# A change to a kernel

A Trainium2 kernel in raw Bass. Each change is traced through the code before it is run; then its result is given, and at the end why.

## The inputs

From the reference program:

~~~python
kernel_name = 'mk_recurrent_d1_jaxref_r8_84aeb4'
_drawn_inputs = setup_inputs
def setup_inputs(seed: int=0):
    np.random.seed(seed)
    _w = jnp.asarray
    def _L0_attn_setup():
        import jax, jax.numpy as jnp
        import numpy as np
        H = 512
        D = 1024
        N = 16
        K = 4
        R = 32
        BATCH = 1
        L = 256
        EPS = 1e-06
        def _rmsnorm(x, w):
            return x * jax.lax.rsqrt(jnp.mean(x * x, axis=-1, keepdims=True) + EPS) * w
        key = jax.random.key(seed)
        ks = jax.random.split(key, 10)
        s = 0.02
        return {'hidden_states': jax.random.normal(ks[0], (BATCH, L, H), jnp.float32), 'W_in': jax.random.normal(ks[1], (2 * D, H), jnp.float32) * s, 'conv_w': jax.random.normal(ks[2], (D, K), jnp.float32) * s, 'conv_b': jax.random.normal(ks[3], (D,), jnp.float32) * s, 'Wx': jax.random.normal(ks[4], (R + 2 * N, D), jnp.float32) * s, 'dt_ln_w': jnp.ones((R,), jnp.float32), 'b_ln_w': jnp.ones((N,), jnp.float32), 'c_ln_w': jnp.ones((N,), jnp.float32), 'Wdt': jax.random.normal(ks[5], (D, R), jnp.float32) * s, 'dt_bias': jax.random.normal(ks[6], (D,), jnp.float32) * s, 'A': -jnp.exp(jax.random.normal(ks[7], (D, N), jnp.float32) * 0.5), 'D_param': jnp.ones((D,), jnp.float32), 'W_out': jax.random.normal(ks[8], (H, D), jnp.float32) * s}
    _L0_attn_in = _L0_attn_setup()
    def _L0_ffn_setup():
        import jax, jax.numpy as jnp
        import numpy as np
        HIDDEN = 512
        INTER = 1376
        key = jax.random.key(seed)
        k0, k1, k2, k3 = jax.random.split(key, 4)
        scale_h = 1.0 / np.sqrt(HIDDEN)
        scale_i = 1.0 / np.sqrt(INTER)
        return {'x': jax.random.normal(k0, (4, 32, HIDDEN), dtype=jnp.float32), 'w_gate': jax.random.normal(k1, (INTER, HIDDEN), dtype=jnp.float32) * scale_h, 'w_up': jax.random.normal(k2, (INTER, HIDDEN), dtype=jnp.float32) * scale_h, 'w_down': jax.random.normal(k3, (HIDDEN, INTER), dtype=jnp.float32) * scale_i}
    _L0_ffn_in = _L0_ffn_setup()
    _d = {'L0_attn_hidden_states': _L0_attn_in['hidden_states'], 'L0_attn_W_in': _L0_attn_in['W_in'], 'L0_attn_conv_w': _L0_attn_in['conv_w'], 'L0_attn_conv_b': _L0_attn_in['conv_b'], 'L0_attn_Wx': _L0_attn_in['Wx'], 'L0_attn_dt_ln_w': _L0_attn_in['dt_ln_w'], 'L0_attn_b_ln_w': _L0_attn_in['b_ln_w'], 'L0_attn_c_ln_w': _L0_attn_in['c_ln_w'], 'L0_attn_Wdt': _L0_attn_in['Wdt'], 'L0_attn_dt_bias': _L0_attn_in['dt_bias'], 'L0_attn_A': _L0_attn_in['A'], 'L0_attn_D_param': _L0_attn_in['D_param'], 'L0_attn_W_out': _L0_attn_in['W_out'], 'L0_ffn_w_gate': _L0_ffn_in['w_gate'], 'L0_ffn_w_up': _L0_ffn_in['w_up'], 'L0_ffn_w_down': _L0_ffn_in['w_down']}
    _x0 = _d['L0_attn_hidden_states']
    _d['L0_attn_hidden_states'] = jax.random.normal(jax.random.fold_in(jax.random.key(seed), 1), (4, 512, 512), dtype=_x0.dtype)
    del _x0
    return _d
def setup_inputs(seed=0):
    import zlib
    import numpy as np
    out = dict(_drawn_inputs(seed))
    spreads = {'L0_attn_dt_ln_w': (1.0, 0.2),
     'L0_attn_b_ln_w': (1.0, 0.2),
     'L0_attn_c_ln_w': (1.0, 0.2),
     'L0_attn_D_param': (1.0, 0.2)}
    factors = {}
    for name, (base, spread) in spreads.items():
        noise = np.random.default_rng([zlib.crc32(name.encode()), seed]).standard_normal(out[name].shape)
        drawn = base * np.exp(spread * noise) if base else spread * noise
        out[name] = jnp.asarray(drawn.astype(out[name].dtype))
    for name, factor in factors.items():
        out[name] = (out[name] * factor).astype(out[name].dtype)
    return out
~~~

## The kernel

This version passes the check below. Parts that the changes do not touch are left out, as marked.

~~~python
import numpy as np
import concourse.bass as bass
from concourse import mybir
from concourse.alu_op_type import AluOpType as ALU
from contextlib import ExitStack
NB, T, H, D, N, R, KC, I = 4, 512, 512, 1024, 16, 32, 4, 1376
P = 128
KH, KD, KI, TC = H // P, D // P, -(-I // P), T // P
HF = 2
JH = KD // HF
JQ = 2
QH = JH // JQ
UNITS = N * HF
F = R + 2 * N
LN_EPS, RMS_EPS = 1e-5, 1e-6
# ... lines 16 to 21 stand in the diff
SPLITS = E_DOWN - E_GATE
AT_OUT, AT_GATE, AT_FFN = 0, KD // 2, KD
AT_XT = AT_FFN + KI
AT_U = AT_XT + 1
AT_DOWN = AT_U + KD // 2
AT_SSM, AT_DTT = AT_DOWN + 3, UNITS - 1
AT_LN = AT_FFN + 2
ENTRY_AT = ([(AT_OUT + e, E_OUT + e) for e in range(KD // 2)] + [(AT_GATE + e, E_GATE + e) for e in range(KD // 2)]
            + [(AT_FFN + e, E_FFN + e) for e in range(KI)] + [(AT_U + e, E_U + e) for e in range(KD // 2)]
            + [(AT_DOWN + e, E_DOWN + e) for e in range(ENTRIES - E_DOWN)])
SPLIT_AT = {**{AT_GATE + e: E_GATE + e for e in range(KD // 2 + KI)}, **{AT_U + e - (e < HI_RING): E_U + e for e in range(KD // 2)}}
def build(nc, x, w_ring, w_x, w_dt, conv_w, conv_b, a_par, d_par, ln_w, ident_d, out):
# ... lines 34 to 38 left out
    with ctx:
# ... lines 40 to 45 left out
        wx = sb("wx", [P, KD, F])
        wdt = sb("wdt", [G, D])
        cw = sb("cw", [P, KD, KC])
# ... lines 49 to 51 left out
        lnw = sb("lnw", [P, F])
        ident = sb("ident", [P, P])
        half = sb("half", [P, 3 * TC])
        ring = sb("ring", [P, W_RING, 2, H])
        w_hi = sb("w_hi", [P, HI_RING, 2, H], fp32r)
        w_lo = sb("w_lo", [P, HI_RING, 2, H], fp32r)
        x_hi = sb("x_hi", [P, KH, T], fp32r)
        x_lo = sb("x_lo", [P, KH, T], fp32r)
        un = sb("un", [P, KD, T])
        u = sb("u", [P, KD, T])
        delta = sb("delta", [P, KD, T])
        v = sb("v", [P, KD, T])
        sgate = sb("sgate", [P, KD, T])
        ssm = sb("ssm", [P, TC, F])
        nrm = sb("nrm", [P, TC, FN])
        cs = sb("cs", [P, TC, N])
        dtB = sb("dtB", [G + N, T])
# ... lines 69 to 71 left out
        h = sb("h", [P, 2, JH, T])
        yT = sb("yT", [P, TC, D])
        gffn = sb("gffn", [P, TC, H])
        S = sb("S", [P, KI, T])
        stats = sb("stats", [P, TC, 6])
        mv = sb("mv", [P, 3, TC])
        rstd = sb("rstd", [P, 2, TC])
        ms = sb("ms", [P, 3, TC, 3])
        xt = un[:, 0:TC, :]
        xres = S[:, 0:TC, :]
        o = S[:, TC:2 * TC, :]
        log_r = [S[:, TC + r, :] for r in range(LOG_RING)]
        pj = [ps(f"pj{i}") for i in range(4)]
        aux = [ps(f"aux{i}") for i in range(2)]
        hT = [ps(f"hT{i}") for i in range(2)]
        xT_bank = [aux[0], aux[1], pj[2], pj[3]]
# ... lines 88 to 93 stand in the diff
        half_done = sem("half_done")
        w_in = [sem(f"w_in{r}") for r in range(W_RING)]
        x_in = sem("x_in")
        ln_stat = sem("ln_stat")
        ln_aggr = sem("ln_aggr")
        ln_var = sem("ln_var")
        ln_rstd = sem("ln_rstd")
        xn_done = sem("xn_done")
        xT_ps = sem("xT_ps")
        xh_done = sem("xh_done")
        xT_done = sem("xT_done")
# ... lines 105 to 108 left out
        tap_done = sem("tap_done")
        th_done = sem("th_done")
        th1_done = sem("th1_done")
        u_done = sem("u_done")
        ssm_ps = sem("ssm_ps")
        sq_done = sem("sq_done")
# ... lines 115 to 125 left out
        sp_done = sem("sp_done")
        del_done = sem("del_done")
# ... lines 128 to 136 left out
        sg_done = sem("sg_done")
# ... lines 138 to 149 left out
        og_done = sem("og_done")
        o_done = sem("o_done")
        xr_in = sem("xr_in")
        out_dma = sem("out_dma")
        consts = [(wx, w_x), (wdt, w_dt), (cw, conv_w), (cb, conv_b), (apar, a_par), (dpar, d_par), (ident, ident_d)]
        N_CONST = 16 * (len(consts) + 1)
        SU = UNITS * QH
        def loaded(b, k, no_u=False):
            a_seq = len(range(k % W_RING, ENTRIES, W_RING))
            u_seq = len([e for e in range(E_U, E_DOWN) if e % W_RING == k % W_RING])
            return 16 * (b * a_seq + k // W_RING + 1 - (u_seq if no_u else 0))
        def split(b, k):
            return KD // 2 + b * SPLITS + k - E_GATE + 1
        def wait_used(eng, b, k, first):
            if k < E_GATE and first or E_GATE <= k < E_DOWN:
# ... lines 165 to 169 left out
        def sequences(eng, body):
            body(0, True, False)
            with eng.Fori(1, NB - 1) as b:
                body(b, False, False)
            body(NB - 1, False, True)
# ... lines 175 to 178 left out
        def _(sp):
            def load(k, source):
                sp.dma_start(ring[:, k % W_RING], w_ring[source]).then_inc(w_in[k % W_RING], 16)
            def b_rows(c):
                sp.wait_ge(dtT_done, c + 1)
                sp.dma_start(b_dram, dtB[G:G + N, :]).then_inc(b_out, 16)
# ... lines 185 to 188 left out
            for dst, src in consts:
                sp.dma_start(dst[:], src).then_inc(const_in, 16)
            sp.dma_start(lnw[:, :], ln_w.partition_broadcast(P)).then_inc(const_in, 16)
            for e in range(KD // 2):
                if e >= W_RING:
                    sp.wait_ge(lo_done, e - W_RING + 1)
                load(e, E_U + e)
            b_rows(0)
            def sequence(b, first, last):
                entry_at = dict(ENTRY_AT)
                for i in range(UNITS):
                    k = entry_at.get(i)
                    if k is not None and not (last and E_U <= k < E_DOWN) and not (first and k + W_RING < E_GATE):
                        nxt = k + W_RING
                        while last and E_U <= nxt < E_DOWN:
                            nxt += W_RING
                        if nxt < ENTRIES:
                            wait_used(sp, b, k, first)
# ... lines 207 to 211 left out
                for k in range(ENTRIES - W_RING, ENTRIES):
                    wait_used(sp, b, k, first)
                    load(k % W_RING, E_OUT + k % W_RING)
                sp.dma_start(xres, rows(x, b)).then_inc(xr_in, 16)
                if not last:
                    b_rows(b + 1)
            sequences(sp, sequence)
            for k in range(W_RING, N_OUT):
                wait_used(sp, NB, k - W_RING, False)
                load(k, E_OUT + k)
            sp.wait_ge(o_done, NB * TC)
            sp.dma_start(rows(out, NB - 1), o).then_inc(out_dma, 16)
            sp.wait_ge(out_dma, NB * 16)
        @block.scalar
        def _(act):
# ... lines 227 to 229 left out
            def round_x(c):
                for k in range(KH):
                    act.wait_ge(xT_ps, c * KH + k + 1)
                    nc.scalar.copy(x_hi[:, k, :], xT_bank[k][:, :]).then_inc(xh_done, 1)
            def round_w(slot, k):
                nc.scalar.copy(w_hi[:, (k - E_GATE) % HI_RING], ring[:, slot]).then_inc(hi_done, 1)
            def round_entry(b, k):
                act.wait_ge(w_in[k % W_RING], loaded(b, k))
                before = k - HI_RING
# ... lines 239 to 242 left out
                elif before < E_U:
                    act.wait_ge(fu_ps, b * KI + before - E_FFN + 1)
                else:
                    act.wait_ge(u_ps, (b + 1) * KD + 2 * (before - E_U + 1))
                round_w(k % W_RING, k)
            def round_first(e):
                act.wait_ge(w_in[e % W_RING], 16 * (e // W_RING + 1))
                if e >= HI_RING:
                    act.wait_ge(u_ps, 2 * (e - HI_RING + 1))
                round_w(e % W_RING, E_U + e)
            def first_tap(c, j):
                act.wait_ge(u_ps, c * KD + j + 1)
                nc.scalar.activation(un[:, j, :], u_bank[j][:, :], ACT.Identity, bias=cb[:, j:j + 1],
                                     scale=cw[:, j, KC - 1:KC]).then_inc(tap0_done, 1)
            def conv_tanh(c, j):
                act.wait_ge(tap_done, (c * KD + j + 1) * (KC - 1))
                if j >= TC:
                    act.wait_ge(u_done, c * KD + j - TC + 1)
                nc.scalar.activation(gffn[:, j % TC, :], un[:, j, :], ACT.Tanh).then_inc(th_done, 1)
            def conv_plus1(c, j):
                act.wait_ge(th_done, c * KD + j + 1)
# ... lines 264 to 273 stand in the diff
                    act.wait_ge(dBu_done, c * SU)
                nc.scalar.copy(dtB[:, :], aux[1][0:G + N, :]).then_inc(dtT_done, 1)
# ... lines 276 to 292 stand in the diff
            round_x(0)
            for j in range(KD + 1):
                if j < KD:
                    first_tap(0, j)
                    if j % 2 == 1 and j // 2 + HI_RING < KD // 2:
# ... lines 298 to 304 stand in the diff
                    n, hf, s = i // HF, i % HF, i * QH + q
                    if n == 0:
                        act.wait_ge(del_done, b * KD + hf * JH + (q + 1) * JQ)
                    if s >= S_RING:
                        act.wait_ge(scan_done, b * SU + s - S_RING + 1)
                    for e in range(JQ):
                        j = hf * JH + q * JQ + e
                        done = nc.scalar.activation(dA[:, s % S_RING, e, 1:T], delta[:, j, 1:T], ACT.Exp,
# ... lines 313 to 329 stand in the diff
                    if 0 <= e < KD // 2:
                        for j in (2 * e, 2 * e + 1):
                            act.wait_ge(gt_ps, b * KD + j + 1)
                            nc.scalar.activation(sgate[:, j, :], gate_bank[j][:, :], ACT.Tanh, scale=0.5).then_inc(gtt_done, 1)
                    t = i - AT_FFN - 2
                    if 0 <= t < KI:
                        act.wait_ge(fg_ps, b * KI + t + 1)
                        if t >= TC:
                            act.wait_ge(fs_done, b * KI + t - TC + 1)
                        nc.scalar.activation(gffn[:, t % TC, :], pj[2 * t % 4][:, :], ACT.Tanh, scale=0.5).then_inc(fth_done, 1)
                    e = i - AT_U - 4
                    if 0 <= e < KD // 2 and not last:
# ... lines 342 to 345 left out
                        for j in (2 * e, 2 * e + 1):
                            conv_plus1(b + 1, j)
                    e = i - AT_U - 2
                    if 0 <= e < KD // 2 and not last:
                        for j in (2 * e, 2 * e + 1):
                            first_tap(b + 1, j)
                    if i == AT_SSM + 3 and not last:
                        squares(b + 1)
                    if i == UNITS - 1:
                        act.wait_ge(fs_done, (b + 1) * KI)
                        if not last:
                            act.wait_ge(u_done, (b + 2) * KD)
                        act.wait_ge(dn_used, (b + 1) * N_DOWN)
                        for c in range(TC):
                            nc.scalar.activation(gffn[:, c, :], pj[c][:, :], ACT.Tanh, scale=0.5).then_inc(gth_done, 1)
                for i in range(UNITS):
# ... lines 362 to 369 left out
                    if i in SPLIT_AT and not (last and SPLIT_AT[i] >= E_U):
                        round_entry(b, SPLIT_AT[i])
                    if i == AT_XT + 1 and not last:
                        round_x(b + 1)
                if not last:
# ... lines 375 to 377 left out
        def _(pool):
            pool.wait_ge(init_done, 4)
            def power_ln(c):
                pool.wait_ge(ln_var, c + 1)
                nc.gpsimd.tensor_tensor(rstd[:, 1, :], rstd[:, 0, :], half[:, 0:TC], ALU.pow).then_inc(ln_rstd, 1)
            def power_rms(c):
                pool.wait_ge(mse_done, (c + 1) * 2)
                nc.gpsimd.tensor_tensor(ms[:, 2].rearrange("p c g -> p (c g)"), ms[:, 1].rearrange("p c g -> p (c g)"),
                                        half[:, :], ALU.pow).then_inc(rms_done, 1)
            def rest_w(slot, k, count):
                pool.wait_ge(hi_done, count)
                nc.gpsimd.tensor_tensor(w_lo[:, (k - E_GATE) % HI_RING], ring[:, slot], w_hi[:, (k - E_GATE) % HI_RING].bitcast(fp32),
                                        ALU.subtract).then_inc(lo_done, 1)
            def times_gate(b, first_j, end_j):
# ... lines 392 to 402 stand in the diff
                    n, hf = i // HF, i % HF
                    if i == AT_LN + TC + 2 and not last:
                        power_ln(b + 1)
                    if hf == 0:
                        pool.wait_ge(b_in[n % B_RING], b * 16 * (N // B_RING) + 16 * (n // B_RING + 1))
                    for q in range(QH):
                        s = i * QH + q
                        j = hf * JH + q * JQ
                        if n == 0:
                            pool.wait_ge(v_done, b * (KD // JQ) + j // JQ + 1)
                        if s >= S_RING:
                            pool.wait_ge(scan_done, b * SU + s - S_RING + 1)
                        nc.gpsimd.tensor_tensor(dBu[:, s % S_RING, :, :], v[:, j:j + JQ, :],
                                                bb[:, n % B_RING, :].unsqueeze(1).to_broadcast([P, JQ, T]),
                                                ALU.mult).then_inc(dBu_done, 1)
                    if i in SPLIT_AT and not (last and SPLIT_AT[i] >= E_U):
                        k = SPLIT_AT[i]
                        rest_w(k % W_RING, k, split(b, k))
# ... lines 421 to 428 stand in the diff
                    power_rms(b + 1)
                times_gate(b, 0, 2)
            sequences(pool, sequence)
            times_gate(NB - 1, 2, KD)
        @block.vector
        def _(dve):
            nc.vector.memset(half[:, :], -0.5).then_inc(init_done, 1)
            nc.vector.memset(nrm[:, :, R:G], 1.0).then_inc(init_done, 1)
            for e in range(JQ):
                nc.vector.memset(dA[:, :, e, 0:1], 0.0).then_inc(init_done, 1)
            def ln_stats(c, t):
# ... lines 440 to 442 left out
            def ln_variance(c):
                dve.wait_ge(ln_stat, (c + 1) * TC)
                nc.vector.tensor_tensor(mv[:, 0, :], stats[:, :, 1], stats[:, :, 4], ALU.add).then_inc(ln_aggr, 1)
                nc.vector.tensor_tensor(mv[:, 1, :], stats[:, :, 1], stats[:, :, 4], ALU.subtract).then_inc(ln_aggr, 1)
                nc.vector.tensor_tensor(mv[:, 2, :], stats[:, :, 2], stats[:, :, 5], ALU.add).then_inc(ln_aggr, 1)
                dve.wait_ge(ln_aggr, c * 6 + 3)
                nc.vector.tensor_scalar(mv[:, 0, :], mv[:, 0, :], 0.5, None, ALU.mult).then_inc(ln_aggr, 1)
                nc.vector.tensor_tensor(mv[:, 1, :], mv[:, 1, :], mv[:, 1, :], ALU.mult).then_inc(ln_aggr, 1)
                nc.vector.tensor_scalar(mv[:, 2, :], mv[:, 2, :], 1.0 / H, LN_EPS, ALU.mult, ALU.add).then_inc(ln_aggr, 1)
                dve.wait_ge(ln_aggr, c * 6 + 6)
                nc.vector.scalar_tensor_tensor(out=rstd[:, 0, :], in0=mv[:, 1, :], scalar=0.25, in1=mv[:, 2, :],
                                               op0=ALU.mult, op1=ALU.add).then_inc(ln_var, 1)
            def ln_apply(c, t):
                if t == 0:
# ... lines 457 to 464 stand in the diff
            def taps(c, j):
                acc = un[:, j, :]
                for k in range(1, KC):
                    if k == 1:
                        dve.wait_ge(tap0_done, c * KD + j + 1)
                    else:
                        dve.wait_ge(tap_done, (c * KD + j) * (KC - 1) + k - 1)
# ... lines 472 to 483 stand in the diff
                dve.wait_ge(ms_done, (c + 1) * 2)
                nc.vector.tensor_scalar(ms[:, 1, :, 0:1], ms[:, 0, :, 0:1], 1.0 / R, RMS_EPS, ALU.mult, ALU.add).then_inc(mse_done, 1)
                nc.vector.tensor_scalar(ms[:, 1, :, 1:3], ms[:, 0, :, 1:3], 1.0 / N, RMS_EPS, ALU.mult, ALU.add).then_inc(mse_done, 1)
            def rms_apply(c):
                dve.wait_ge(rms_done, c + 1)
                nc.vector.tensor_tensor(ssm[:, :, 0:R], ssm[:, :, 0:R], ms[:, 2, :, 0:1].to_broadcast([P, TC, R]),
                                        ALU.mult).then_inc(nm_done, 1)
                bc = ssm[:, :, R:F].rearrange("p c (g n) -> p c g n", n=N)
                nc.vector.tensor_tensor(bc, bc, ms[:, 2, :, 1:3].unsqueeze(3).to_broadcast([P, TC, 2, N]),
                                        ALU.mult).then_inc(nm_done, 1)
                dve.wait_ge(nm_done, (c + 1) * 2)
                w = lnw[:, :].unsqueeze(1)
                nc.vector.tensor_tensor(nrm[:, :, 0:R], ssm[:, :, 0:R], w[:, :, 0:R].to_broadcast([P, TC, R]),
                                        ALU.mult).then_inc(nrm_done, 1)
                nc.vector.tensor_tensor(nrm[:, :, G:FN], ssm[:, :, R:F], w[:, :, R:F].to_broadcast([P, TC, 2 * N]),
                                        ALU.mult).then_inc(nrm_done, 1)
            def hand_c(c):
# ... lines 501 to 509 stand in the diff
                nc.vector.tensor_tensor(v[:, j:j + JQ, :], delta[:, j:j + JQ, :], un[:, j:j + JQ, :],
                                        ALU.mult).then_inc(v_done, 1)
            def times_g(b, part):
                if part == 0:
                    dve.wait_ge(out_used, (b + 1) * N_OUT)
# ... lines 515 to 526 stand in the diff
            dve.wait_ge(const_in, N_CONST)
            nc.vector.tensor_scalar(cw[:, :, :], cw[:, :, :], 0.5, None, ALU.mult).then_inc(half_done, 1)
# ... lines 529 to 541 stand in the diff
            for j in range(JH):
                step_size(0, j)
                if j % JQ == JQ - 1:
                    inputs(0, j // JQ)
            def sequence(b, first, last):
                def add_state(i, c):
                    n, hf = i // HF, i % HF
                    y = yT[:, c, hf * JH * P:(hf + 1) * JH * P]
                    cn = cs[:, c, n:n + 1]
                    dve.wait_ge(hT_ps, b * UNITS * TC + i * TC + c + 1)
                    if n == 0:
                        dve.wait_ge(cs_done, b + 1)
                        nc.vector.tensor_scalar(y, hT[c % 2][:, :], cn, None, ALU.mult).then_inc(y_done, 1)
                    else:
                        dve.wait_ge(y_done, b * UNITS * TC + (i - HF) * TC + c + 1)
                        nc.vector.scalar_tensor_tensor(out=y, in0=hT[c % 2][:, :], scalar=cn, in1=y,
                                                       op0=ALU.mult, op1=ALU.add).then_inc(y_done, 1)
                def ffn_tile(t, part):
                    if part == 0:
                        if t == 0 and not first:
                            dve.wait_ge(o_done, b * TC)
                        if t == TC and not first:
                            dve.wait_ge(out_dma, b * 16)
                        dve.wait_ge(fth_done, b * KI + t + 1)
                        nc.vector.scalar_tensor_tensor(out=S[:, t, :], in0=gffn[:, t % TC, :], scalar=1.0, in1=pj[2 * t % 4][:, :],
                                                       op0=ALU.add, op1=ALU.mult).then_inc(fs_done, 1)
                    else:
                        dve.wait_ge(fu_ps, b * KI + t + 1)
                        dve.wait_ge(fs_done, b * KI + t + 1)
                        nc.vector.scalar_tensor_tensor(out=S[:, t, :], in0=S[:, t, :], scalar=0.5, in1=pj[(2 * t + 1) % 4][:, :],
                                                       op0=ALU.mult, op1=ALU.mult).then_inc(f_done, 1)
# ... lines 573 to 580 stand in the diff
                        dve.wait_ge(gtt_done, b * KD + j + 1)
                        nc.vector.scalar_tensor_tensor(out=sgate[:, j, :], in0=sgate[:, j, :], scalar=1.0,
                                                       in1=gate_bank[j][:, :], op0=ALU.add, op1=ALU.mult).then_inc(sg_done, 1)
                    t = i - AT_FFN - 2
                    if 0 <= t < KI:
                        ffn_tile(t, part)
                    if not last:
                        if 0 <= i - AT_LN < TC and part == 1:
                            ln_stats(b + 1, i - AT_LN)
                        if i == AT_LN + TC and part == 1:
# ... lines 591 to 598 stand in the diff
                        if i == AT_SSM + 3 and part == 0:
                            rms_squares(b + 1)
                        if i == AT_SSM + 4 and part == 0:
                            rms_apply(b + 1)
                    if i == UNITS - 1:
                        for c in range(part * TC // 2, (part + 1) * TC // 2):
                            dve.wait_ge(gth_done, b * TC + c + 1)
                            nc.vector.scalar_tensor_tensor(out=gffn[:, c, :], in0=gffn[:, c, :], scalar=1.0, in1=pj[c][:, :],
                                                           op0=ALU.add, op1=ALU.mult).then_inc(g_done, 1)
                for i in range(UNITS):
                    for q in range(QH):
# ... lines 610 to 614 left out
                        nc.vector.tensor_tensor_scan(
# ... lines 616 to 618 left out
                            0.0, ALU.mult, ALU.add).then_inc(scan_done, 1)
                        if i == 0 and q == QH - 1:
                            for j in range(JH, KD):
# ... lines 622 to 630 left out
                if not last:
                    dve.wait_ge(y_done, (b + 1) * UNITS * TC)
                    hand_c(b + 1)
                dve.wait_ge(ud_done, (b + 1) * KD)
                for j in range(KD):
                    dve.wait_ge(yb_ps, b * KD + j + 1)
                    nc.vector.tensor_tensor(u[:, j, :], u[:, j, :], yb_bank[j % 4][:, :], ALU.add).then_inc(yu_done, 1)
                    if j in (1, 3) and not last:
                        for t in (j - 1, j):
                            step_size(b + 1, t)
                        inputs(b + 1, j // JQ)
# ... lines 642 to 648 stand in the diff
            def transpose_x(c, k):
                if k == 0:
                    pe.wait_ge(xn_done, (c + 1) * TC)
                for t in range(TC):
                    done = nc.tensor.transpose(xT_bank[k][:, t * P:(t + 1) * P], xt[:, t, k * P:(k + 1) * P], ident[:, :])
                done.then_inc(xT_ps, 1)
            def from_x(bank, k, part, ready):
                hi, lo = w_hi[:, (k - E_GATE) % HI_RING, part], w_lo[:, (k - E_GATE) % HI_RING, part]
                products = [(w, xs, kk) for w, xs in ((lo, x_hi), (hi, x_lo), (hi, x_hi)) for kk in range(KH)]
                for p, (w, xs, kk) in enumerate(products):
# ... lines 659 to 672 stand in the diff
                    done = nc.tensor.matmul(aux[1][0:G + N, t * P:(t + 1) * P], nrm[:, t, 0:G + N], ident[:, :],
                                            start=True, stop=True)
                done.then_inc(dtT_ps, 1)
            def to_delta(c, j):
                if j == 0:
                    pe.wait_ge(dtT_done, c + 1)
                if j >= 4:
                    pe.wait_ge(del_done, c * KD + j - 3)
                nc.tensor.matmul(pj[j % 4][:, :], wdt[:, j * P:(j + 1) * P], dtB[0:G, :],
                                 start=True, stop=True).then_inc(z_ps, 1)
            for k in range(KH):
                transpose_x(0, k)
            pe.wait_ge(xT_done, KH)
            for j in range(KD):
                if j % 2 == 0:
                    pe.wait_ge(lo_done, j // 2 + 1)
# ... lines 689 to 696 stand in the diff
                to_delta(0, j)
            def out_part(b, e, part, end=False):
                j = 2 * e + part
                if part == 0:
                    pe.wait_ge(w_in[e % W_RING], loaded(b, E_OUT + e, end))
                pe.wait_ge(yg_done, (b - 1) * KD + j + 1)
                for c in range(TC):
                    done = nc.tensor.matmul(pj[c][:, :], u[:, j, c * P:(c + 1) * P], ring[:, e % W_RING, part, :],
                                            start=(j == 0), stop=(j == KD - 1))
                if part == 1:
                    done.then_inc(out_used, 1)
            def sequence(b, first, last):
                def weights(k):
                    if k < E_DOWN:
                        pe.wait_ge(lo_done, split(b, k))
                    else:
                        pe.wait_ge(w_in[k % W_RING], loaded(b, k, last))
                def job(i, part):
                    e = i - AT_OUT
                    if 0 <= e < N_OUT and not first:
                        if e == 0 and part == 0:
                            pe.wait_ge(del_done, (b + 1) * KD)
                        out_part(b, e, part)
                    e = i - AT_GATE
                    if 0 <= e < KD // 2:
# ... lines 722 to 724 left out
                        if j >= 6:
                            pe.wait_ge(sg_done, b * KD + j - 5)
                        elif j == 2 and first:
                            pe.wait_ge(del_done, KD)
                        elif j == 2:
                            pe.wait_ge(og_done, b * TC)
                        from_x(gate_bank[j], E_GATE + e, part, gt_ps)
                    t = i - AT_FFN
                    if 0 <= t < KI:
                        if part == 0:
                            weights(E_FFN + t)
                        if t < 2:
                            pe.wait_ge(sg_done, b * KD + 3 + 2 * t + part)
# ... lines 738 to 747 stand in the diff
                        j = 2 * e + part
                        if part == 0:
                            weights(E_U + e)
                        if j == 0:
                            pe.wait_ge(f_done, (b + 1) * KI)
                            pe.wait_ge(xT_done, (b + 2) * KH)
                        if 4 <= j < 6:
                            pe.wait_ge(tap_done, ((b + 1) * KD + j - 3) * (KC - 1))
                        from_x(u_bank[j], E_U + e, part, u_ps)
                    e = i - AT_DOWN
                    t = 2 * e + part
                    if 0 <= e and t < KI:
                        if part == 0:
                            weights(E_DOWN + e)
                        if t == 0:
                            pe.wait_ge(f_done, (b + 1) * KI)
                            if not last:
                                pe.wait_ge(tap_done, ((b + 1) * KD + 6) * (KC - 1))
                        for c in range(TC):
                            done = nc.tensor.matmul(pj[c][:, :], S[:, t, c * P:(c + 1) * P],
                                                    ring[:, (E_DOWN + e) % W_RING, part, :],
                                                    start=(t == 0), stop=(t == KI - 1))
                        if part == 1 or t == KI - 1:
# ... lines 771 to 777 stand in the diff
                    pe.wait_ge(yu_done, b * KD)
                for i in range(UNITS):
                    pe.wait_ge(scan_done, b * SU + (i + 1) * QH)
                    for c in range(TC):
                        if i > 0 or c >= 2:
                            pe.wait_ge(y_done, b * UNITS * TC + i * TC + c - 1)
                        for j in range(JH):
                            done = nc.tensor.transpose(hT[c % 2][:, j * P:(j + 1) * P], h[:, i % 2, j, c * P:(c + 1) * P],
                                                       ident[:, :])
                        done.then_inc(hT_ps, 1)
                        if c % 2 == 1:
                            job(i, c // 2)
                def y_back(j):
                    if j >= 4:
                        pe.wait_ge(yu_done, b * KD + j - 3)
                    for c in range(TC):
                        done = nc.tensor.transpose(yb_bank[j % 4][:, c * P:(c + 1) * P], yT[:, c, j * P:(j + 1) * P],
                                                   ident[:, :])
                    done.then_inc(yb_ps, 1)
                if not last:
# ... lines 798 to 801 left out
                for j in range(0, KD, 2):
                    y_back(j)
                    y_back(j + 1)
                    if j + 2 < KD and not last:
# ... lines 806 to 808 left out
            pe.wait_ge(g_done, NB * TC)
            for e in range(N_OUT):
                for part in range(2):
                    out_part(NB, e, part, end=True)
def kernel(**inputs):
# ... lines 814 to 823 left out
    def columns(w):
        return w.reshape(KH, P, -1, P).transpose(2, 1, 0, 3).reshape(-1, P, KH * P)
# ... lines 826 to 853 left out
    out = nc.dram_tensor("out", (NB, T, H), mybir.dt.float32, kind="ExternalOutput").ap()
# ... lines 855 to 857 left out
~~~

## The check

Each version is built for the chip and then run in the instruction-level simulator with its race detector on. The run must end, and the outputs must be finite and agree with the reference within bounds. A version can fail by a data race, a semaphore race, a deadlock, NaN or inf, wrong values, a read of memory that it has not written, or a refusal by the build. The simulator fills memory that was never written with NaN and refuses most reads of bytes that still belong to an earlier tile.

## Change 1, to the kernel above

~~~diff
--- before.py
+++ after.py
@@ -16,6 +16,7 @@
 W_RING, HI_RING, B_RING, S_RING, LOG_RING = 2, 2, 2, 3, 6
 G = R + 1
 FN = F + 1
+Z_MAX = 88.0
 E_OUT, E_GATE, E_FFN, E_U, E_DOWN = 0, KD // 2, KD, KD + KI, KD + KI + KD // 2
 N_OUT, N_DOWN = KD // 2, -(-KI // 2)
 ENTRIES = E_DOWN + N_DOWN
@@ -88,6 +89,7 @@
         yb_bank = [hT[0], hT[1], aux[0], aux[1]]
         u_bank = [pj[j % 4] for j in range(6)] + aux
         gate_bank = aux + pj + aux
+        ssm_bank0 = hT + pj[2:]
         b_dram = nc.dram_tensor("b_rows", [N, T], fp32, kind="Internal").ap()
         const_in = sem("const_in")
         init_done = sem("init_done")
@@ -264,10 +266,11 @@
                 nc.scalar.activation(gffn[:, j % TC, :], gffn[:, j % TC, :], ACT.Copy, bias=1.0).then_inc(th1_done, 1)
             def squares(c):
                 act.wait_ge(ssm_ps, c + 1)
-                p_ssm = aux[0][:, 0:TC * F].rearrange("p (c f) -> p c f", f=F)
-                nc.scalar.copy(ssm[:, :, :], p_ssm).then_inc(sq_done, 1)
-                nc.scalar.activation(nrm[:, :, 0:R], p_ssm[:, :, 0:R], ACT.Square).then_inc(sq_done, 1)
-                nc.scalar.activation(nrm[:, :, G:FN], p_ssm[:, :, R:F], ACT.Square).then_inc(sq_done, 1)
+                copy_squares(slice(0, TC), aux[0][:, 0:TC * F].rearrange("p (c f) -> p c f", f=F))
+            def copy_squares(t, p_ssm):
+                nc.scalar.copy(ssm[:, t, :], p_ssm)
+                nc.scalar.activation(nrm[:, t, 0:R], p_ssm[:, :, 0:R], ACT.Square)
+                nc.scalar.activation(nrm[:, t, G:FN], p_ssm[:, :, R:F], ACT.Square).then_inc(sq_done, 1)
             def hand_dt(c):
                 act.wait_ge(dtT_ps, c + 1)
                 if not (isinstance(c, int) and c == 0):
@@ -276,17 +279,13 @@
                 nc.scalar.preload_act_table_set("natural_log_exp_and_others")
             def softplus(c, p):
                 pair = (2 * p, 2 * p + 1)
-                k = c * 3 * KD + 6 * p
                 for j in pair:
                     act.wait_ge(z_ps, c * KD + j + 1)
                     if j >= LOG_RING:
                         act.wait_ge(del_done, c * KD + j - LOG_RING + 1)
-                    nc.scalar.activation(log_r[j % LOG_RING], pj[j % 4][:, :], ACT.Abs).then_inc(sp_done, 1)
+                    nc.scalar.activation(log_r[j % LOG_RING], pj[j % 4][:, :], ACT.Exp).then_inc(sp_done, 1)
                 for j in pair:
-                    act.wait_ge(sp_done, k + j % 2 + 1)
-                    nc.scalar.activation(log_r[j % LOG_RING], log_r[j % LOG_RING], ACT.Exp, scale=-1.0).then_inc(sp_done, 1)
-                for j in pair:
-                    act.wait_ge(sp_done, k + j % 2 + 3)
+                    act.wait_ge(sp_done, c * 2 * KD + 4 * p + j % 2 + 1)
                     nc.scalar.activation(log_r[j % LOG_RING], log_r[j % LOG_RING], ACT.Ln, bias=1.0).then_inc(sp_done, 1)
             for e in range(HI_RING):
                 round_first(e)
@@ -298,7 +297,10 @@
                         round_first(j // 2 + HI_RING)
                 if j > 0:
                     conv_tanh(0, j - 1)
-            squares(0)
+                    conv_plus1(0, j - 1)
+            act.wait_ge(ssm_ps, 1)
+            for t in range(TC):
+                copy_squares(slice(t, t + 1), ssm_bank0[t][:, 0:F].unsqueeze(1))
             hand_dt(0)
             def sequence(b, first, last):
                 def decay(i, q):
@@ -313,17 +315,18 @@
                                                     scale=apar[:, j, n:n + 1])
                     done.then_inc(dA_done, 1)
                 def side(i):
-                    if i in (AT_GATE + 1, AT_GATE + 2):
-                        if i == AT_GATE + 1 and not first:
+                    e = i - AT_GATE - 1
+                    if 0 <= e < KD // 2:
+                        if e == 0 and not first:
                             act.wait_ge(out_used, b * N_OUT)
-                        for j in range(*((0, JH) if i == AT_GATE + 1 else (JH, KD))):
+                        for j in (2 * e, 2 * e + 1):
                             nc.scalar.activation(u[:, j, :], un[:, j, :], ACT.Copy,
                                                  scale=dpar[:, j:j + 1]).then_inc(ud_done, 1)
-                    if i == AT_GATE + 3 and not last:
+                    if i == AT_GATE + 5 and not last:
                         act.wait_ge(ud_done, (b + 1) * KD)
                         act.wait_ge(v_done, (b + 1) * (KD // JQ))
                         act.dma_start(xt, rows(x, b + 1)).then_inc(x_in, 16)
-                    if i == AT_FFN + 1 and not first:
+                    if i == AT_FFN + 3 and not first:
                         act.wait_ge(o_done, b * TC)
                         act.dma_start(rows(out, b - 1), o).then_inc(out_dma, 16)
                     e = i - AT_GATE - 2
@@ -392,11 +395,17 @@
                 for j in range(first_j, end_j):
                     pool.wait_ge(yu_done, b * KD + j + 1)
                     nc.gpsimd.tensor_tensor(u[:, j, :], u[:, j, :], sgate[:, j, :], ALU.mult).then_inc(yg_done, 1)
+            def conv_silu(c, j):
+                pool.wait_ge(th1_done, c * KD + j + 1)
+                nc.gpsimd.tensor_tensor(un[:, j, :], gffn[:, j % TC, :], un[:, j, :], ALU.mult).then_inc(u_done, 1)
+            power_ln(0)
             for e in range(HI_RING):
                 rest_w(e % W_RING, E_U + e, e + 1)
-            power_ln(0)
-            for e in range(HI_RING, KD // 2):
-                rest_w(e % W_RING, E_U + e, e + 1)
+            for j in range(KD):
+                e = j // 2 + HI_RING
+                if j % 2 == 0 and e < KD // 2:
+                    rest_w(e % W_RING, E_U + e, e + 1)
+                conv_silu(0, j)
             power_rms(0)
             def sequence(b, first, last):
                 for i in range(UNITS):
@@ -421,8 +430,7 @@
                     e = i - AT_U - 4
                     if 0 <= e < KD // 2 and not last:
                         for j in (2 * e, 2 * e + 1):
-                            pool.wait_ge(th1_done, b * KD + j + 1)
-                            nc.gpsimd.tensor_tensor(un[:, j, :], gffn[:, j % TC, :], un[:, j, :], ALU.mult).then_inc(u_done, 1)
+                            conv_silu(b + 1, j)
                     if i < HF and not first:
                         times_gate(b - 1, *((2, JH) if i == 0 else (JH, KD)))
                 if not last:
@@ -457,8 +465,8 @@
                     dve.wait_ge(ln_rstd, c + 1)
                 nc.vector.tensor_scalar(xt[:, t, :], xt[:, t, :], mv[:, 0, t:t + 1], rstd[:, 1, t:t + 1],
                                         ALU.subtract, ALU.mult).then_inc(xn_done, 1)
-            def rest_x(c):
-                for k in range(KH):
+            def rest_x(c, first_k, end_k):
+                for k in range(first_k, end_k):
                     dve.wait_ge(xh_done, c * KH + k + 1)
                     nc.vector.tensor_tensor(x_lo[:, k, :], xT_bank[k][:, :], x_hi[:, k, :].bitcast(fp32),
                                             ALU.subtract).then_inc(xT_done, 1)
@@ -472,12 +480,8 @@
                     nc.vector.scalar_tensor_tensor(
                         out=acc[:, k:T], in0=u_bank[j][:, 0:T - k], scalar=cw[:, j, KC - 1 - k:KC - k],
                         in1=acc[:, k:T], op0=ALU.mult, op1=ALU.add).then_inc(tap_done, 1)
-            def conv_silu(c, j):
-                dve.wait_ge(th_done, c * KD + j + 1)
-                nc.vector.scalar_tensor_tensor(out=un[:, j, :], in0=gffn[:, j % TC, :], scalar=1.0, in1=un[:, j, :],
-                                               op0=ALU.add, op1=ALU.mult).then_inc(u_done, 1)
             def rms_squares(c):
-                dve.wait_ge(sq_done, (c + 1) * 3)
+                dve.wait_ge(sq_done, c + TC)
                 nc.vector.tensor_reduce(ms[:, 0, :, 0:1], nrm[:, :, 0:R], AX.X, ALU.add).then_inc(ms_done, 1)
                 nc.vector.tensor_reduce(ms[:, 0, :, 1:3], nrm[:, :, G:FN].rearrange("p c (g n) -> p c g n", n=N),
                                         AX.X, ALU.add).then_inc(ms_done, 1)
@@ -501,9 +505,9 @@
                 dve.wait_ge(nrm_done, (c + 1) * 2)
                 nc.vector.tensor_copy(cs[:, :, :], nrm[:, :, G + N:FN]).then_inc(cs_done, 1)
             def step_size(c, j):
-                dve.wait_ge(sp_done, c * 3 * KD + 6 * (j // 2) + 5 + j % 2)
-                nc.vector.scalar_tensor_tensor(out=delta[:, j, :], in0=pj[j % 4][:, :], scalar=0.0, in1=log_r[j % LOG_RING],
-                                               op0=ALU.max, op1=ALU.add).then_inc(del_done, 1)
+                dve.wait_ge(sp_done, c * 2 * KD + 4 * (j // 2) + 3 + j % 2)
+                nc.vector.scalar_tensor_tensor(out=delta[:, j, :], in0=log_r[j % LOG_RING], scalar=Z_MAX, in1=pj[j % 4][:, :],
+                                               op0=ALU.min, op1=ALU.max).then_inc(del_done, 1)
             def inputs(c, p):
                 j = p * JQ
                 dve.wait_ge(del_done, c * KD + j + JQ)
@@ -515,12 +519,11 @@
                 for c in range(part * TC // 2, (part + 1) * TC // 2):
                     nc.vector.scalar_tensor_tensor(out=o[:, c, :], in0=pj[c][:, :], scalar=0.25, in1=gffn[:, c, :],
                                                    op0=ALU.mult, op1=ALU.mult).then_inc(og_done, 1)
-            def residual(b, part):
-                if part == 0:
+            def residual(b, c):
+                if c == 0:
                     dve.wait_ge(xr_in, (b + 1) * 16)
-                for c in range(part * TC // 2, (part + 1) * TC // 2):
-                    dve.wait_ge(og_done, b * TC + c + 1)
-                    nc.vector.tensor_tensor(o[:, c, :], o[:, c, :], xres[:, c, :], ALU.add).then_inc(o_done, 1)
+                dve.wait_ge(og_done, b * TC + c + 1)
+                nc.vector.tensor_tensor(o[:, c, :], o[:, c, :], xres[:, c, :], ALU.add).then_inc(o_done, 1)
             for t in range(TC):
                 ln_stats(0, t)
             ln_variance(0)
@@ -529,13 +532,10 @@
             nc.vector.tensor_scalar(cb[:, :], cb[:, :], 0.5, None, ALU.mult).then_inc(half_done, 1)
             for t in range(TC):
                 ln_apply(0, t)
-            rest_x(0)
+            rest_x(0, 0, KH)
             dve.wait_ge(half_done, 2)
-            for j in range(KD + 1):
-                if j < KD:
-                    taps(0, j)
-                if j > 0:
-                    conv_silu(0, j - 1)
+            for j in range(KD):
+                taps(0, j)
             rms_squares(0)
             rms_apply(0)
             hand_c(0)
@@ -573,8 +573,8 @@
                 def side(i, part):
                     if i == AT_GATE + 1 and not first:
                         times_g(b - 1, part)
-                    if i == AT_GATE + 3 and not first:
-                        residual(b - 1, part)
+                    if 0 <= i - AT_GATE - 2 < TC and part == 1 and not first:
+                        residual(b - 1, i - AT_GATE - 2)
                     e = i - AT_GATE - 2
                     if 0 <= e < KD // 2:
                         j = 2 * e + part
@@ -591,8 +591,8 @@
                             ln_variance(b + 1)
                         if 0 <= i - AT_LN - TC - 2 < 2:
                             ln_apply(b + 1, 2 * (i - AT_LN - TC - 2) + part)
-                        if i == AT_XT + 1 and part == 1:
-                            rest_x(b + 1)
+                        if i == AT_XT + 1:
+                            rest_x(b + 1, 2 * part, 2 * part + 2)
                         e = i - AT_U - 2
                         if 0 <= e < KD // 2:
                             taps(b + 1, 2 * e + part)
@@ -642,7 +642,8 @@
             sequences(dve, sequence)
             for part in range(2):
                 times_g(NB - 1, part)
-                residual(NB - 1, part)
+                for c in range(part * TC // 2, (part + 1) * TC // 2):
+                    residual(NB - 1, c)
         @block.tensor
         def _(pe):
             pe.wait_ge(const_in, N_CONST)
@@ -659,14 +660,8 @@
                     done = nc.tensor.matmul(bank[:, :], w[:, kk * P:(kk + 1) * P], xs[:, kk, :],
                                             start=(p == 0), stop=(p == len(products) - 1))
                 done.then_inc(ready, 1)
-            def to_ssm(c, t):
-                if t == 0:
-                    pe.wait_ge(u_done, (c + 1) * KD)
-                for j in range(KD):
-                    done = nc.tensor.matmul(aux[0][:, t * F:(t + 1) * F], un[:, j, t * P:(t + 1) * P], wx[:, j, :],
-                                            start=(j == 0), stop=(j == KD - 1))
-                if t == TC - 1:
-                    done.then_inc(ssm_ps, 1)
+            def to_ssm(dst, t, j):
+                return nc.tensor.matmul(dst, un[:, j, t * P:(t + 1) * P], wx[:, j, :], start=(j == 0), stop=(j == KD - 1))
             def transpose_dt(c):
                 pe.wait_ge(nrm_done, (c + 1) * 2)
                 for t in range(TC):
@@ -689,8 +684,12 @@
                 if 4 <= j < 6:
                     pe.wait_ge(tap_done, (j - 3) * (KC - 1))
                 from_x(u_bank[j], E_U + j // 2, j % 2, u_ps)
-            for t in range(TC):
-                to_ssm(0, t)
+            pe.wait_ge(tap_done, 4 * (KC - 1))
+            for j in range(KD):
+                pe.wait_ge(u_done, j + 1)
+                for t in range(TC):
+                    done = to_ssm(ssm_bank0[t][:, 0:F], t, j)
+            done.then_inc(ssm_ps, 1)
             transpose_dt(0)
             pe.wait_ge(tap_done, KD * (KC - 1))
             for j in range(KD):
@@ -738,10 +737,13 @@
                         else:
                             pe.wait_ge(f_done if part else fs_done, b * KI + t - 1)
                         from_x(pj[(2 * t + part) % 4], E_FFN + t, part, fu_ps if part else fg_ps)
+                    if i == AT_XT - 1 and part == 1 and not last:
+                        pe.wait_ge(sg_done, (b + 1) * KD)
+                        for k in range(2):
+                            transpose_x(b + 1, k)
                     if i == AT_XT and part == 0 and not last:
                         pe.wait_ge(f_done, (b + 1) * KI - 1)
-                        pe.wait_ge(sg_done, (b + 1) * KD)
-                        for k in range(KH):
+                        for k in range(2, KH):
                             transpose_x(b + 1, k)
                     e = i - AT_U
                     if 0 <= e < KD // 2 and not last:
@@ -771,7 +773,12 @@
                             done.then_inc(dn_used, 1)
                     t = 2 * (i - AT_SSM) + part
                     if 0 <= t < TC and not last:
-                        to_ssm(b + 1, t)
+                        if t == 0:
+                            pe.wait_ge(u_done, (b + 2) * KD)
+                        for j in range(KD):
+                            done = to_ssm(aux[0][:, t * F:(t + 1) * F], t, j)
+                        if t == TC - 1:
+                            done.then_inc(ssm_ps, 1)
                     if i == AT_DTT and part == 0 and not last:
                         transpose_dt(b + 1)
                 if not first:
~~~

### Trace

1. Hunks in order.
- Constant `Z_MAX`.
- `ssm_bank0 = hT + pj[2:]`, i.e. hT0, hT1, pj2, pj3.
- `squares` splits off `copy_squares`; `sq_done` gets one increment per call instead of three.
- `softplus`: Abs/Exp/Ln becomes Exp/Ln, and `sp_done` goes from 24 to 16 per sequence.
- ACT prologue: adds `conv_plus1` and copies from four banks.
- ACT `side`: `u` products spread over i=5..8, x load at i=9, out store at i=11.
- Pool: `conv_silu` takes over c=0; `power_ln(0)` moves first.
- DVE: `rest_x` split, `conv_silu` removed, `sq_done` and `sp_done` waits changed, `step_size` is min/max, `residual` goes per c at i=6..9.
- PE: `to_ssm` per (t, j), prologue ssm in four banks, x transposes split between i=18 and i=19.

2. Prologue PSUM banks: does ssm overwrite a live bank? `u_bank` is pj0..3, pj0, pj1, aux0, aux1, so pj2 and pj3 carry only j=2,3. `pe.wait_ge(tap_done, 4 * (KC - 1))` is 12, and DVE issues taps in order with each waiting on its predecessor, so taps 0..3 have finished; `first_tap` came before them. DVE may still read pj0, pj1 and aux, which are other banks. hT has no earlier user in the printed code. Each bank holds one accumulation group of 8 matmuls with `start=(j == 0)`. The Trainium skill's page on PSUM warns about two groups open in one bank; here the four open groups sit in four banks.

3. Who overwrites those banks next? `to_delta(0, 2)` writes pj2 after `dtT_done` 1, which ACT's `hand_dt(0)` gives after all `copy_squares`. The first hT transpose waits `scan_done` QH, behind a scan needing ACT's `decay`, issued after the copies. `transpose_dt(0)` writes aux1 behind `nrm_done`, which DVE raises after all taps. These reuses are ordered.

4. Does `sq_done` still cover everything? Prologue: four calls give 4; `rms_squares(0)` waits c+TC=4. Sequence 1 raises it to 5, and the wait is 5; c=3 waits 7. Only the third ACT instruction increments. ScalarE's queue is strict FIFO by the skill's PSUM page, and the increment fires on completion of an instruction that streams behind the first two. The printed `decay` likewise increments only on its last activation. Shapes: source `[P,1,64]`, destination `ssm[:, t:t+1, :]`; nrm slices are `[P,1,32]`. Column R of nrm keeps its memset.

5. Does the prologue conv deadlock? Pool: `rest_w` 0, 1, 2, silu 0, silu 1, `rest_w` 3, silu 2 and on. `rest_w(2)` needs hi_done 3: ACT at j=1 runs `round_first(2)`, needing u_ps 2, which PE gives from lo_done 1. Silu 0 needs th1_done 1, from ACT just after, needing tap_done 3. `rest_w(3)` needs hi_done 4: ACT j=3, u_ps 4, which needs lo_done 2. Silu 1 before it needs th1 2, from ACT at j=2. PE j=4 needs lo_done 3 and tap_done 3; j=6 needs lo_done 4. ACT's tanh 4 needs u_done 1. No cycle appears. `power_ln(0)` first needs ln_var from x loads only, not from lo_done; the x-load lines are left out, but no weight product feeds it.

6. Are the conv counts consistent? `conv_plus1(0, j)` now gives th1_done 8 in the prologue, so the later `c * KD + j + 1` with c=b+1 starts at 9: matches. gffn reuse: `conv_tanh` waits u_done j-3, raised by Pool after reading that slot. `cw` and `cb` are halved, so (tanh+1)*un is still silu. DVE's later read of un in `inputs` has no direct u_done wait in the prologue; it follows PE's u_done waits through ssm_ps, ACT and sq_done.

7. Softplus: are waits and values right? Pair p=0: Exp gives 1, 2; Ln waits 1, 2 and gives 3, 4; `step_size(0)` waits 3, `step_size(1)` waits 4. Pair 3: Exp 13, 14, Ln 15, 16; `step_size(7)` waits 12+3+1=16. Sequence 1 starts at 16. Values: ln(1+e^z) exceeds z, so max against z leaves it; as arithmetic alone, an infinite log would be clamped to 88 and then replaced by z. Here z comes from 32 normalised terms times 0.02 weights, far below overflow. The operation has one PSUM input, in1, and log_r is SBUF, which VectorE permits. `natural_log_exp_and_others` holds both functions.

8. ACT `u` products: e=0..3 at i=5..8, two each, eight ud_done. The out_used wait stays at e=0, before every write. At i=9, x load waits ud_done and v_done for the whole sequence, so un[0:4] is no longer read. `ln_stats` begins at i=10. The same `side` rebinds `e` afterwards, so the gate code is unaffected.

9. Residual: c=0..3 at i=6, 7, 8, 9, part 1, after `times_g` at i=5. xr_in is awaited at c=0 and og_done per c. `ffn_tile(0)` at i=10 overwrites xres after waiting o_done `b*TC`, reached at i=9. ACT stores o at i=11 after the same count; S[4] is written at i=14 after out_dma. ACT at i=11 needs nothing of DVE at i=14: decay waits only for the scan S_RING=3 steps back. The epilogue runs c=0,1 then 2,3, with og_done raised by the preceding `times_g`.

10. Early transposes: KI=11, AT_XT=19. At i=18 part 1 PE writes aux0, aux1 after sg_done for all gates, the last readers of aux. xn_done is reached by `ln_apply` at DVE i=16, 17. At i=19 part 0, f_done 11(b+1)-1 covers t=9, whose banks are 18%4=2 and 19%4=3, exactly pj2 and pj3; t=10 uses pj0, pj1. Does ACT's `round_x` then overwrite x_hi too early? The last FFN `from_x` (t=10, part 1) stands above the new block in `job(18, 1)`, and matmuls complete in program order, so xT_ps follows the last read. x_lo follows via xh_done.

11. `rest_x` part 0 now sits at DVE (20, 0). Can ACT reach `round_x` at i=20 while DVE waits there? decay s=41 needs scan_done 39, already met. Tanh t=10 needs fg_ps from PE job(18, 0). `round_entry` for E_U+1 needs fu_ps of t=10, from job(18, 1), before the transposes. xh_done +2 needs only those first transposes; even k=2,3 need f_done of t=9, done by DVE at i=19. Exact placement of `add_state` and ACT's decays is left out; with a one-unit lag, y_done 76 for job(19, 0) is reached during i=19. No cycle shows.

12. In-loop `to_ssm`: u_done (b+2)*KD at t=0, four groups one after another in aux0, ssm_ps at t=3: earlier groups are complete when `start` clears bits.

13. Weighing: no fault was found. The riskiest accesses are the prologue ssm groups in pj2/pj3, closed by `pe.wait_ge(tap_done, 4 * (KC - 1))`, and the half-earlier `rest_x`, closed by the i=18 transposes. Remaining doubt lies in single increments covering three ACT writes and in the omitted loop lines. The forecast is a pass.

Verdict before the run: it passes the check (chance of passing: 87 in 100).

### Result

The version passed the check.

## Why change 1 passed

A near version failed with a data race:

~~~text
PsumBankConflict: PSUM bank conflict (core 0): PE WRITE(pj2) and the earlier DVE READ(pj2) both use PSUM bank 2, partitions 0-31, and nothing orders them: the earlier instruction is DVE instruction #34 and engine PE is only synchronized with DVE instructions through #31.
[cut]
~~~

From that version to this one:

~~~diff
--- before.py
+++ after.py
@@ -685,4 +685,5 @@
                     pe.wait_ge(tap_done, (j - 3) * (KC - 1))
                 from_x(u_bank[j], E_U + j // 2, j % 2, u_ps)
+            pe.wait_ge(tap_done, 4 * (KC - 1))
             for j in range(KD):
                 pe.wait_ge(u_done, j + 1)
~~~

The place most open to failure is the prologue's new `ssm_bank0 = hT + pj[2:]`. In `u_bank`, pj2 and pj3 hold columns j=2 and j=3, which DVE's `taps` read three times each. The first trip of the new PE loop, j=0, already writes pj2 at t=2 and pj3 at t=3.

The loop's own wait, `pe.wait_ge(u_done, j + 1)`, proves only that column 0 is through its convolution. The earlier `pe.wait_ge(tap_done, (j - 3) * (KC - 1))` reaches 6 at j=5, so columns 0 and 1 are covered. `pe.wait_ge(tap_done, 4 * (KC - 1))` raises the covered count to 12, the taps of columns 0 to 3.

The near version lacks that line. Its message says PE is synchronized with DVE through #31 while #34 reads pj2. The gap of three fits one column's taps, so #31 is likely the last tap of j=1 and #34 the last tap of j=2.

The kernel before the change accumulated in `aux[0]` after `u_done` had reached `(c + 1) * KD`, so every tap was done. The deciding rule is in the PSUM page of the Trainium skill (order two engines by bank and quadrant) and in the message.

On a chip. No chip run of this version is shown, and a pass in the simulator leaves that open.

The trace in hindsight. The forecast was right. Step 2 decided it: it named pj2 and pj3, their columns and the count 12, which is the line the near version lacks.

Step 2 is false in "each waiting on its predecessor": only k=2 and k=3 wait on `tap_done`; k=1 waits on `tap0_done`. The count of 12 still covers columns 0 to 3.

The pass settles in the simulator step 13's doubt about one `sq_done` increment behind three ACT writes. Step 5 noted left-out x-load lines, and step 11 rested on an assumed one-unit lag for `add_state`, the DVE code that raises `y_done`; the run found no deadlock.

To carry over. When an accumulation moves into PSUM banks that another engine still reads, compare the writer's first trip into each bank with the wait count that covers that bank's last reader. A per-column wait such as `u_done` 1 does not cover columns 2 and 3.
